# A change to a kernel

A Trainium2 kernel in raw Bass. Each change is traced through the code before it is run; then its result is given, and at the end why.

## The inputs

From the reference program:

~~~python
kernel_name = 'mk_gnn_resnorm_d1_gnn_r32_4e9b6c'
_drawn_inputs = setup_inputs
def setup_inputs(seed: int=0):
    np.random.seed(seed)
    _w = jnp.asarray
    def _rec_inputs():
        import jax
        import jax.numpy as jnp
        _gk = jax.random.key(seed)
        x = -0.000202 + 1 * jax.random.normal(jax.random.fold_in(_gk, 1), (3125, 128), jnp.float32)
        _s = jax.random.randint(jax.random.fold_in(_gk, 2), (25000,), 0, 3125, jnp.int32)
        _d = jax.random.randint(jax.random.fold_in(_gk, 3), (25000,), 0, 3125, jnp.int32)
        _loop = jnp.arange(3125, dtype=jnp.int32)
        src = jnp.concatenate([_s, _d, _loop])
        dst = jnp.concatenate([_d, _s, _loop])
        _o = jnp.argsort(dst, stable=True)
        src = src[_o]
        dst = dst[_o]
        edge_attr_128 = -8.513e-05 + 0.999844 * jax.random.normal(jax.random.fold_in(_gk, 12), (53125, 128), jnp.float32)
        return (x, src, dst, edge_attr_128)
    x, src, dst, edge_attr_128 = _rec_inputs()
    def _L0_gnn_setup():
        import jax, jax.numpy as jnp
        import numpy as np
        N_NODES = 50000
        N_EDGES = 20000
        EMB = 128
        BN_EPS = 1e-05
        key = jax.random.key(seed)
        ks = jax.random.split(key, 8)
        node_feat = jax.random.normal(ks[0], (N_NODES, EMB), dtype=jnp.float32)
        edge_feat = jax.random.normal(ks[1], (N_EDGES, EMB), dtype=jnp.float32)
        src = jax.random.randint(ks[2], (N_EDGES,), 0, N_NODES, dtype=jnp.int64)
        dst = jax.random.randint(ks[3], (N_EDGES,), 0, N_NODES, dtype=jnp.int64)
        eps = jnp.zeros((1,), dtype=jnp.float32)
        W1 = jax.random.normal(ks[4], (EMB, 2 * EMB), dtype=jnp.float32) * (1.0 / np.sqrt(EMB))
        b1 = jnp.zeros((2 * EMB,), dtype=jnp.float32)
        gamma = jnp.ones((2 * EMB,), dtype=jnp.float32)
        beta = jnp.zeros((2 * EMB,), dtype=jnp.float32)
        W2 = jax.random.normal(ks[5], (2 * EMB, EMB), dtype=jnp.float32) * (1.0 / np.sqrt(2 * EMB))
        b2 = jnp.zeros((EMB,), dtype=jnp.float32)
        return {'node_feat': node_feat, 'edge_feat': edge_feat, 'src': src, 'dst': dst, 'eps': eps, 'W1': W1, 'b1': b1, 'gamma': gamma, 'beta': beta, 'W2': W2, 'b2': b2}
    _L0_gnn_all = _L0_gnn_setup()
    _L0_gnn_in = {k: v for k, v in _L0_gnn_all.items() if k in ('eps', 'W1', 'b1', 'gamma', 'beta', 'W2', 'b2')}
    del _L0_gnn_all
    return {'x': x, 'src': src, 'dst': dst, 'edge_attr_128': edge_attr_128, 'L0_gnn_eps': _L0_gnn_in['eps'], 'L0_gnn_W1': _L0_gnn_in['W1'], 'L0_gnn_b1': _L0_gnn_in['b1'], 'L0_gnn_gamma': _L0_gnn_in['gamma'], 'L0_gnn_beta': _L0_gnn_in['beta'], 'L0_gnn_W2': _L0_gnn_in['W2'], 'L0_gnn_b2': _L0_gnn_in['b2']}
def setup_inputs(seed=0):
    import zlib
    import numpy as np
    out = dict(_drawn_inputs(seed))
    spreads = {'L0_gnn_b1': (0.0, 0.1),
     'L0_gnn_gamma': (1.0, 0.2),
     'L0_gnn_beta': (0.0, 0.1),
     'L0_gnn_b2': (0.0, 0.1)}
    factors = {}
    for name, (base, spread) in spreads.items():
        noise = np.random.default_rng([zlib.crc32(name.encode()), seed]).standard_normal(out[name].shape)
        drawn = base * np.exp(spread * noise) if base else spread * noise
        out[name] = jnp.asarray(drawn.astype(out[name].dtype))
    for name, factor in factors.items():
        out[name] = (out[name] * factor).astype(out[name].dtype)
    return out
~~~

## The kernel

This version passes the check below. Parts that the changes do not touch are left out, as marked.

~~~python
from contextlib import ExitStack
import concourse.bass as bass
from concourse import mybir
ALU = mybir.AluOpType
ACT = mybir.ActivationFunctionType
AX_X = mybir.AxisListType.X
F32 = mybir.dt.float32
F16 = mybir.dt.float16
BF16 = mybir.dt.bfloat16
I32 = mybir.dt.int32
U32 = mybir.dt.uint32
P = 128
BANK = 512
LN_EPS = 1e-5
BN_EPS = 1e-5
ROWS = 2
GROUP = P * ROWS
WIN = 20
CHUNK = 3
STEPS_A = 11
ORDER = "CGCGCGCCGCGCGCCG"
A_C = ORDER.count("C")
A_G = ORDER.count("G")
HALF = 4
B_G = 5
RING = 4
RING_C = 3
SPARE = 120
PAD = 8192
PARTS = 3
def gnn_layer(nc, x, src, dst, edge, eps, w1, b1, gamma, beta, w2, b2, out):
    N, D = x.shape
    E = src.shape[0]
    H = w1.shape[1]
    HH = H // P
    NT = -(-N // P)
    NL = N - (NT - 1) * P
    NB = -(-N // BANK)
    Q = -(-E // (2 * GROUP))
    QW = 2 * GROUP
    QL = E - (Q - 1) * QW
    G = 2 * Q
    GL = E - (G - 1) * GROUP
    T = G * ROWS
    GC = STEPS_A * A_C
    STEPS_B = NT // B_G
    GF = A_G
    CHUNKS = A_C // CHUNK
    STEP_W = A_C + A_G
    WA = GF
    WB = WA + STEPS_A * STEP_W
    CB = 2 * -(-(GC * GROUP * N // E + SPARE // 2 + WIN) // 8)
    CNT = 4 * CB
    KEYS = NT * WIN
    HJ = 2 * ROWS
    assert D == P and H == HH * P and GL > 0 and Q <= P and 4 * Q <= BANK and QW - QL <= GL
    assert NT % B_G == 0 and WB + NT == G and KEYS <= BANK and CB <= BANK and NT == 4 * (NB - 1) + 1
    assert A_C == CHUNKS * CHUNK and A_C % RING_C == 0 and STEP_W % RING == 0 and HALF < B_G <= A_G
    place_c = [p for p in range(STEP_W) if ORDER[p] == "C"]
    place_g = [p for p in range(STEP_W) if ORDER[p] == "G"]
    def halves(n):
        return (0, HALF), (HALF, n)
    def width(b):
        return min(BANK, N - b * BANK)
    def rows_of(t):
        return NL if t == NT - 1 else P
    x_main = x[0:(NT - 1) * P, :].rearrange("(t p) d -> p t d", p=P)
    out_v = out[0:(NT - 1) * P, :].rearrange("(t p) d -> p t d", p=P)
    with ExitStack() as ctx:
        def sb(name, shape, dt=F32):
            return ctx.enter_context(nc.sbuf_tensor(name, shape, dt))
        def sem(name):
            return ctx.enter_context(nc.semaphore(name))
        big = sb("big", [P, NT * CNT // 2])
        at = [0]
        def part(n):
            v = big[:, at[0]:at[0] + n]
            at[0] += n
            assert at[0] <= NT * CNT // 2
            return v
        cnt = big[:, :].bitcast(F16).rearrange("p (t n) -> p t n", t=NT)
        cnt32 = big[:, :].rearrange("p (t n) -> p t n", t=NT)
        hT = part(HH * N).rearrange("p (h n) -> p h n", h=HH)
        yN = part(NT * D).rearrange("p (t d) -> p t d", d=D)
        oN = part(NT * D).rearrange("p (t d) -> p t d", d=D)
        hit_all = part(NB * BANK).rearrange("p (b n) -> p b n", b=NB)
        msg = part(ROWS * D).rearrange("p (j d) -> p j d", d=D)
        at[0] = 0
        srcf, dstf, dstm, keyf, lof = (part(QW)[0:Q, :] for _ in range(5))
        hiq, loq = (part(QW)[0:Q, :].bitcast(I32) for _ in range(2))
        xr = part(NT * D).rearrange("p (t d) -> p t d", d=D)
        at[0] = 0
        xN = sb("xN", [P, NT, D])
        xp = sb("xp", [P, NT, PARTS, D], BF16)
        aggT = sb("aggT", [P, N + WIN])
        w1_sb = sb("w1_sb", [P, H])
        w2_sb = sb("w2_sb", [P, HH, D])
        col = sb("col", [P, 3, HH])
        row = sb("row", [1, D + 1])
        ones = sb("ones", [P, P])
        zeros = sb("zeros", [P, P])
        diff = sb("diff", [P, P])
        ident = sb("ident", [P, P])
        iota_w = sb("iota_w", [P, HALF * ROWS, WIN])
        iota_k = sb("iota_k", [P, KEYS], F16)
        iota_b = sb("iota_b", [P, BANK])
        b2e = sb("b2e", [P, D + 1])
# ... lines 108 to 112 left out
        high = sb("high", [P, G])
        lowi = sb("lowi", [P, G], I32)
        gaps = sb("gaps", [P, 3, G])
        most = sb("most", [P, 4])
# ... lines 117 to 119 left out
        dcol = sb("dcol", [P, Q, HJ])
        rel = sb("rel", [P, T + 2 * B_G])
        key = sb("key", [P, T])
        nlo = sb("nlo", [P, Q, HJ])
        srci = sb("srci", [P, Q, HJ], I32)
        idx = sb("idx", [P, 2, HALF * ROWS], I32)
        ebuf = sb("ebuf", [P, CHUNKS, CHUNK, ROWS * D])
        erest = sb("erest", [P, CHUNKS, CHUNK, ROWS * D])
        elast = sb("elast", [P, CHUNKS, CHUNK, ROWS * D], BF16)
        egat = sb("egat", [P, A_G, ROWS * D])
        grow = sb("grow", [P, ROWS, D])
        hit = sb("hit", [P, CHUNKS, CHUNK * ROWS, WIN], BF16)
        hit_f = sb("hit_f", [P, A_G, ROWS, WIN])
        hit_k = sb("hit_k", [P, RING_C, ROWS, KEYS], F16)
        far = sb("far", [P, ROWS, P], F16)
        hit_l = sb("hit_l", [P, RING_C, ROWS, P], F16)
        bst = sb("bst", [P, HH, NB, 6])
        bag = sb("bag", [P, HH, 2])
# ... lines 138 to 150 left out
        ps = ctx.enter_context(nc.psum_tensor("ps", [P, 8, BANK], F32))
        SUMS = RING
# ... lines 153 to 182 left out
        s_hg = sem("s_hg")
# ... lines 184 to 186 left out
        s_cw = sem("s_cw")
        s_cc = sem("s_cc")
# ... lines 189 to 224 left out
        def upper(v):
            return v.bitcast(BF16).rearrange("p (c two) -> p c two", two=2)[:, :, 1]
# ... lines 227 to 234 left out
        def _(sp):
# ... lines 236 to 244 left out
                def group(g):
                    sp.dma_start(ebuf[:, 0, 0, :], edge_g[:, g, :]).then_inc(s_ge, 16)
# ... lines 247 to 254 left out
            with sp.Else():
                def chunk(c, a):
                    sp.dma_start(ebuf[:, a, :, :], edge_g[:, bass.ds(c * CHUNK, CHUNK), :]).then_inc(s_edge[a], 16)
                def slot(g, k):
                    sp.dma_start(egat[:, k, :], edge_g[:, bass.ds(g, 1), :].rearrange("p a c -> p (a c)")
                                 ).then_inc(s_eg[k], 16)
# ... lines 261 to 268 left out
                with sp.Fori(1, STEPS_A) as i:
                    for w in range(STEP_W):
                        if ORDER[w] == "G":
                            k = place_g.index(w)
                            sp.wait_ge(s_win, i * STEP_W + (WA - STEP_W + w + 1))
                            slot(i * A_G + (g0 + k), k)
                        elif place_c.index(w) % CHUNK == CHUNK - 1:
                            a = place_c.index(w) // CHUNK
                            sp.wait_ge(s_win, i * STEP_W + (WA - STEP_W + w + 1))
                            chunk(i * CHUNKS + a, a)
                gb = g0 + STEPS_A * A_G
                for k in range(B_G):
                    sp.wait_ge(s_win, WB - STEP_W + place_g[k] + 1)
                    slot(gb + k, k)
                with sp.Fori(1, STEPS_B - 1) as i:
                    for k in range(B_G):
                        sp.wait_ge(s_win, i * B_G + (WB - B_G + k + 1))
                        slot(i * B_G + (gb + k), k)
                for k in range(B_G - 1):
                    sp.wait_ge(s_win, G - 2 * B_G + k + 1)
                    slot(G - B_G + k, k)
                sp.wait_ge(s_win, G - B_G)
                sp.dma_start(egat[tail_r:tail_r + 1, B_G - 1, 0:D], tail_1).then_inc(s_tail, 16)
                sp.dma_start(egat[0:tail_r, B_G - 1, :], tail_v).then_inc(s_tail, 16)
                sp.wait_ge(s_tail, 32)
                sp.sem_inc(s_eg[B_G - 1], 16)
        @block.gpsimd
        def _(pool):
# ... lines 297 to 306 left out
            pool.wait_ge(s_flag, 1)
            flag = pool.value_load(wide[0:1, 0:1], min_val=0, max_val=1)
            src_c = srci[:, :, :].rearrange("p q k -> p (q k)")
            def gather(to, ix, op=ALU.bypass):
                pool.sem_inc(s_go, 1)
                return nc.gpsimd.indirect_dma_start(to, None, x[:, :], bass.IndirectOffsetOnAxis(ap=ix, axis=0),
                                                    compute_op=op)
            with pool.If(flag != 0):
                with pool.Fori(0, G) as g:
                    pool.wait_ge(s_gm, g * 2)
                    nc.gpsimd.tensor_copy(idx[:, 0, 0:ROWS], src_c[:, bass.ds(g * ROWS, ROWS)]).then_inc(s_gx, 1)
                    pool.wait_ge(s_gx, g + 1)
                    for j in range(ROWS):
                        gather(grow[:, j, :], idx[:, 0, j:j + 1]).then_inc(s_gg, 16)
                    pool.wait_ge(s_gg, g * 32 + 32)
            with pool.Else():
                def stage(g, a, n, count):
                    nc.gpsimd.tensor_copy(idx[:, a, 0:n * ROWS], src_c[:, bass.ds(g * ROWS, n * ROWS)]).then_inc(s_ix, 1)
                    pool.wait_ge(s_ix, count)
                def rows(a, k, loaded):
                    pool.wait_ge(s_eg[k], loaded)
                    for j in range(ROWS):
                        n = (k - a * HALF) * ROWS + j
                        gather(egat[:, k, j * D:(j + 1) * D], idx[:, a, n:n + 1], ALU.add).then_inc(s_gat[k], 16)
                def landed(k, done):
                    pool.wait_ge(s_gat[k], done * 16 * ROWS)
                for a, (k0, k1) in enumerate(halves(GF)):
                    stage(GC + k0, a, k1 - k0, a + 1)
                for a, (k0, k1) in enumerate(halves(GF)):
                    for k in range(k0, k1):
                        rows(a, k, 16)
                g0 = GC + GF
                with pool.Fori(1, STEPS_A + 1) as i:
                    for a, (k0, k1) in enumerate(halves(A_G)):
                        for k in range(k0, k1):
                            landed(k, i)
                        stage(i * A_G + (g0 - A_G + k0), a, k1 - k0, i * 2 + (a + 1))
                        for k in range(k0, k1):
                            rows(a, k, i * 16 + 16)
                for k in range(B_G, A_G):
                    landed(k, 1 + STEPS_A)
                gb = g0 + STEPS_A * A_G
                with pool.Fori(1 + STEPS_A, 1 + STEPS_A + STEPS_B) as i:
                    for a, (k0, k1) in enumerate(halves(B_G)):
                        for k in range(k0, k1):
                            landed(k, i)
                        stage(i * B_G + (gb - (1 + STEPS_A) * B_G + k0), a, k1 - k0, i * 2 + (a + 1))
                        for k in range(k0, k1):
                            rows(a, k, i * 16 + 16)
            pool.wait_ge(s_xt, NB)
            pool.wait_ge(s_xp, 1)
            pool.wait_ge(s_xr, 1)
            pool.wait_ge(s_e1, 2)
            nc.gpsimd.tensor_tensor(xN[:, :, :], xN[:, :, :], b2e[:, 0:D].unsqueeze(1).to_broadcast([P, NT, D]),
                                    ALU.add).then_inc(s_xb, 1)
        @block.scalar
        def _(act):
            act.dma_start(xN[:, 0:NT - 1, :], x_main).then_inc(s_x, 16)
            act.wait_ge(s_xz, 1)
            act.dma_start(xN[0:NL, NT - 1, :], x[(NT - 1) * P:N, :]).then_inc(s_x, 16)
            act.dma_start(row[0:1, 0:D], b2.unsqueeze(0)).then_inc(s_w, 16)
            act.dma_start(row[0:1, D:D + 1], eps.unsqueeze(0)).then_inc(s_w, 16)
            act.dma_start(w1_sb[:, :], w1).then_inc(s_w, 16)
            act.dma_start(w2_sb[:, :, :], w2.rearrange("(h p) d -> p h d", p=P)).then_inc(s_w, 16)
            for k, v in enumerate((b1, gamma, beta)):
                act.dma_start(col[:, k, :], v.rearrange("(h p) -> p h", p=P),
                              allow_slow_non_contiguous=True).then_inc(s_w, 16)
            act.wait_ge(s_cst, 2)
            nc.scalar.activation(warm[0:1, 0:1], ones[0:1, 0:1], ACT.Sqrt).then_inc(s_r0, 1)
            act.wait_ge(s_e1, 2)
            for b in range(NB):
                act.wait_ge(s_xt, b + 1)
                nc.scalar.activation(aggT[:, b * BANK:b * BANK + width(b)], ps[:, b % 2, 0:width(b)], ACT.Copy,
                                     scale=b2e[:, D:D + 1]).then_inc(s_xs, 1)
            act.wait_ge(s_flag, 1)
            flag = act.value_load(wide[0:1, 0:1], min_val=0, max_val=1)
            with act.If(flag == 0):
                def places(c, r, made):
                    for j in range(ROWS):
                        if j == 0:
                            act.wait_ge(s_hl, made)
                        last = nc.scalar.activation(far[:, j, :], iota_k[:, 0:P], ACT.Abs,
                                                    bias=nlo_c[:, bass.ds(c * ROWS + j, 1)])
                    last.then_inc(s_far, 1)
                    act.wait_ge(s_far, made)
                    nc.scalar.activation(hit_l[:, r, :, :], far[:, :, :], ACT.Relu, bias=ones[:, 0:1],
                                         scale=-1.0).then_inc(s_hl, 1)
                nc.scalar.activation(xp[:, :, 0, :], hi_x, ACT.Copy).then_inc(s_xp, 1)
                act.wait_ge(s_xr, 1)
                nc.scalar.activation(xp[:, :, 1, :], hi_r, ACT.Copy).then_inc(s_xp, 1)
                nlo_c = nlo[:, :, :].rearrange("p q k -> p (q k)")
                act.wait_ge(s_rel, 5)
                for c in range(RING_C - 1):
                    places(c, c, c + 1)
                with act.Fori(0, STEPS_A) as i:
                    for m in range(A_C):
                        c_next = i * A_C + (m + RING_C - 1)
                        act.wait_ge(s_cw, i * A_C + (m + RING_C))
                        places(c_next, (m + RING_C - 1) % RING_C, i * A_C + (m + RING_C))
                        first = act.value_load(lowi[0:1, bass.ds(i * A_C + m, 1)], min_val=0, max_val=CNT - WIN)
                        act.wait_ge(s_cw, i * A_C + (m + 1 + RING_C))
                        act.wait_ge(s_cc, i * A_C + (m + 1))
                        nc.scalar.activation(cnt[:, :, bass.ds(first + 1, WIN - 1)],
                                             ps[:, m % RING_C, 0:KEYS].rearrange("p (t n) -> p t n", n=WIN)[:, :, 1:WIN],
                                             ACT.Copy).then_inc(s_cc, 1)
            for b in range(NB):
                for h in range(HH):
                    n = b * HH + h
                    act.wait_ge(s_h, n + 1)
                    nc.scalar.activation(hT[:, h, b * BANK:b * BANK + width(b)], ps[:, n % 4, 0:width(b)],
                                         ACT.Identity, bias=col[:, 0, h:h + 1]).then_inc(s_hd, 1)
            act.wait_ge(s_bn, HH)
            nc.scalar.activation(sd[:, :], bag[:, :, 1], ACT.Sqrt, bias=epsc[:, 0:1]).then_inc(s_sd, 1)
            act.wait_ge(s_sc, 4)
            for b in range(NB):
                hb = hT[:, 0, b * BANK:b * BANK + width(b)]
                nc.scalar.activation(hb, hb, ACT.Relu, scale=scl[:, 0:1], bias=sft[:, 0:1]).then_inc(s_ra, 1)
            for b in range(NB):
                t0, t1 = 4 * b, min(4 * b + 4, NT)
                r = rows_of(t1 - 1)
                act.wait_ge(s_lg, t1)
                nc.scalar.activation(lsd[0:r, t0:t1], lag[0:r, t0:t1, 1], ACT.Sqrt,
                                     bias=epsc[0:r, 1:2]).then_inc(s_ls, 1)
                act.wait_ge(s_ln, b + 1)
                for t in range(t0, t1):
                    nc.scalar.activation(oN[0:r, t, :], yN[0:r, t, :], ACT.Identity, scale=lrs[0:r, t:t + 1],
                                         bias=lnb[0:r, t:t + 1]).then_inc(s_o, 1)
                act.wait_ge(s_o, t1)
                if t1 < NT:
                    act.dma_start(out_v[:, t0:t1, :], oN[:, t0:t1, :]).then_inc(s_out, 16)
                else:
                    act.dma_start(out[(NT - 1) * P:N, :], oN[0:NL, NT - 1, :]).then_inc(s_out, 16)
            act.wait_ge(s_out, 16 * NB)
        @block.tensor
        def _(pe):
            pe.wait_ge(s_cst, 2)
            pe.wait_ge(s_endd, 4)
            nc.tensor.matmul(ps[:, 2, 0:4 * Q], ones[0:Q, :], endd[:, :, :].rearrange("q k r -> q (k r)"),
                             start=True, stop=True).then_inc(s_bc, 1)
            pe.wait_ge(s_id, 1)
            for n, (a, need, count) in enumerate(((srcf, s_qs, 2), (dstm, s_q, 3), (keyf, s_q, 4), (lof, s_qs, 5))):
                pe.wait_ge(need, count)
                v = a.rearrange("q (h p j) -> q h j p", h=2, j=ROWS)
                for k in range(HJ):
                    last = nc.tensor.transpose(ps[:, 3 + n, k * Q:(k + 1) * Q], v[:, k // ROWS, k % ROWS, :],
                                               ident[0:Q, 0:Q])
                last.then_inc(s_turn, 1)
            pe.wait_ge(s_w, 112)
            nc.tensor.matmul(ps[:, 7, 0:D + 1], ones[0:1, :], row[0:1, :], start=True, stop=True).then_inc(s_b2e, 1)
            pe.wait_ge(s_x, 32)
            for b in range(NB):
                if b >= 2:
                    pe.wait_ge(s_xs, b - 1)
                for t in range(4 * b, min(4 * b + 4, NT)):
                    r = rows_of(t)
                    k = (t - 4 * b) * P
                    last = nc.tensor.transpose(ps[:, b % 2, k:k + r], xN[0:r, t, :], ident[0:r, 0:r])
                last.then_inc(s_xt, 1)
            pe.wait_ge(s_flag, 1)
            flag = pe.value_load(wide[0:1, 0:1], min_val=0, max_val=1)
            pe.wait_ge(s_xs, NB)
            pe.wait_ge(s_gz, 1)
            pe.wait_ge(s_rel, 5)
            with pe.If(flag != 0):
                pe.wait_ge(s_cst, 5)
                for b in range(NB):
                    last = nc.tensor.matmul(ps[:, b, :], zeros[:, :], iota_b[:, :], start=True, stop=False,
                                            skip_group_check=True)
                last.then_inc(s_gp, 1)
                with pe.Fori(0, G) as g:
                    for j in range(ROWS):
                        pe.wait_ge(s_gh, g * ROWS + j + 1)
                        for b in range(NB):
                            last = nc.tensor.matmul(ps[:, b, :], msg[:, j, :], hit_all[:, b, :], start=False,
                                                    stop=False, skip_group_check=True)
                        last.then_inc(s_gp, 1)
                for b in range(NB):
                    last = nc.tensor.matmul(ps[:, b, :], zeros[:, :], iota_b[:, :], start=False, stop=True,
                                            skip_group_check=True)
                last.then_inc(s_gp, 1)
                pe.wait_ge(s_agg, NB)
            with pe.Else():
                def edge_parts(v, rows_e, rest, last_part, h, start, stop):
                    for n, e in enumerate((upper(rows_e), upper(rest), last_part)):
                        last = nc.tensor.matmul(v, e, h, start=(start and n == 0), stop=(stop and n == 2))
                    return last
                def gathered(w, bank, k, landed):
                    pe.wait_ge(s_acc, w + 1)
                    pe.wait_ge(s_gat[k], landed)
                    for j in range(ROWS):
                        last = nc.tensor.matmul(ps[:, SUMS + bank, 0:WIN], egat[:, k, j * D:(j + 1) * D],
                                                hit_f[:, k, j, :], start=(j == 0), stop=(j == ROWS - 1))
                    last.then_inc(s_win, 1)
                for k in range(GF):
                    if k % HALF == 0:
                        pe.wait_ge(s_hg, k // HALF + 1)
                    gathered(k, k % RING, k, 16 * ROWS)
                with pe.Fori(0, STEPS_A) as i:
                    for w in range(STEP_W):
                        n = i * STEP_W + (WA + w)
                        bank = (WA + w) % RING
                        if ORDER[w] == "G":
                            k = place_g.index(w)
                            if k % HALF == 0:
                                pe.wait_ge(s_hg, i * 2 + (k // HALF + 3))
                            gathered(n, bank, k, i * (16 * ROWS) + 2 * 16 * ROWS)
                            continue
# ... lines 514 to 528 left out
                        last.then_inc(s_win, 1)
                        pe.wait_ge(s_hk, i * A_C + (m + 1))
                        pe.wait_ge(s_hl, i * A_C + (m + 2))
                        pe.wait_ge(s_ca, i * A_C + (m + 1))
                        for j in range(ROWS):
                            last = nc.tensor.matmul(ps[:, m % RING_C, 0:KEYS], hit_l[:, m % RING_C, j, :],
                                                    hit_k[:, m % RING_C, j, :], start=(j == 0), stop=(j == ROWS - 1))
                        last.then_inc(s_cw, 1)
                pe.wait_ge(s_xp, PARTS)
                pe.wait_ge(s_ca, GC + RING_C)
                for b in range(4):
                    nc.tensor.matmul(ps[:, b, 0:CB], zeros[:, 0:P].bitcast(BF16)[:, 0:P], cnt[:, 0, b * CB:(b + 1) * CB],
                                     start=True, stop=False, skip_group_check=True)
                with pe.Fori(0, STEPS_B) as i:
                    for k in range(B_G):
# ... lines 544 to 549 left out
                        if k % HALF == 0:
                            pe.wait_ge(s_hg, i * 2 + (2 * STEPS_A + k // HALF + 3))
                        pe.wait_ge(s_acc, i * B_G + (WB + k + RING))
                        gathered(i * B_G + (WB + k), k % RING, k, i * (16 * ROWS) + (2 + STEPS_A) * 16 * ROWS)
                for b in range(4):
                    last = nc.tensor.matmul(ps[:, b, 0:CB], zeros[:, 0:P].bitcast(BF16)[:, 0:P], cnt[:, 0, b * CB:(b + 1) * CB],
                                            start=False, stop=True, skip_group_check=True)
                last.then_inc(s_cw, 1)
                pe.wait_ge(s_agg, NB)
            for b in range(NB):
# ... lines 560 to 581 left out
        def _(dve):
# ... lines 583 to 585 left out
            nc.vector.tensor_scalar(ident[:, :], diff[:, :], 0.0, None, ALU.is_equal).then_inc(s_id, 1)
            nc.vector.memset(rel[:, T:T + 2 * B_G], -1.0).then_inc(s_rel, 1)
            nc.vector.memset(epsc[:, 0:1], BN_EPS).then_inc(s_id, 1)
            nc.vector.memset(epsc[:, 1:2], LN_EPS).then_inc(s_id, 1)
            nc.vector.memset(aggT[:, N:N + WIN], 0.0).then_inc(s_id, 1)
            dve.wait_ge(s_idx, 48)
            nc.vector.tensor_copy(dstf, dstq[:, :]).then_inc(s_q, 1)
# ... lines 593 to 613 left out
            dve.wait_ge(s_low, 2)
            nc.vector.tensor_copy(lowi[:, :], low[:, :]).then_inc(s_lowi, 1)
            nc.vector.tensor_tensor(gaps[:, 0, :], high[:, :], low[:, :], ALU.subtract).then_inc(s_low, 1)
            nc.vector.tensor_tensor(gaps[:, 1, 0:G - 1], low[:, 1:G], high[:, 0:G - 1], ALU.subtract).then_inc(s_low, 1)
# ... lines 618 to 634 left out
            dve.wait_ge(s_turn, 1)
            nc.vector.tensor_copy(srci[:, :, :], ps[:, 3, 0:T].rearrange("p (k q) -> p q k", q=Q)).then_inc(s_rel, 1)
            dve.wait_ge(s_rel, 2)
            dve.wait_ge(s_bad, 9)
# ... lines 639 to 648 left out
            dve.wait_ge(s_turn, 2)
            nc.vector.tensor_copy(dcol[:, :, :], ps[:, 4, 0:T].rearrange("p (k q) -> p q k", q=Q)).then_inc(s_dc, 1)
            dve.wait_ge(s_dc, 1)
            nc.vector.tensor_tensor(rel[:, 0:T].rearrange("p (g j) -> p g j", j=ROWS),
# ... lines 653 to 655 left out
            key_v = key[:, :].rearrange("p (q k) -> p q k", k=HJ)
            nc.vector.tensor_copy(key_v, ps[:, 5, 0:T].rearrange("p (k q) -> p q k", q=Q)).then_inc(s_dc, 1)
            dve.wait_ge(s_dc, 2)
            key_v = key[:, :].rearrange("p (g j) -> p g j", j=ROWS)
# ... lines 660 to 663 left out
            dve.wait_ge(s_b2e, 1)
            nc.vector.tensor_copy(b2e[:, :], ps[:, 7, 0:D + 1]).then_inc(s_e1, 1)
            dve.wait_ge(s_e1, 1)
            nc.vector.tensor_scalar(b2e[:, D:D + 1], b2e[:, D:D + 1], 1.0, None, ALU.add).then_inc(s_e1, 1)
# ... lines 668 to 670 left out
            dve.wait_ge(s_x, 32)
            flag = dve.value_load(wide[0:1, 0:1], min_val=0, max_val=1)
            with dve.If(flag != 0):
                dc = dcol[:, :, :].rearrange("p q k -> p (q k)")
                with dve.Fori(0, G) as g:
                    dve.wait_ge(s_ge, g * 16 + 16)
                    dve.wait_ge(s_gg, g * 32 + 32)
                    for j in range(ROWS):
# ... lines 679 to 681 left out
                        for b in range(NB):
                            last = nc.vector.tensor_scalar(hit_all[:, b, :], iota_b[:, :], float(b * BANK),
                                                           dc[:, bass.ds(g * ROWS + j, 1)], ALU.add, ALU.is_equal)
                        dve.wait_ge(s_gm, g * ROWS + (j + 1))
                        last.then_inc(s_gh, 1)
                dve.wait_ge(s_gp, G * ROWS + 2)
                for b in range(NB):
                    v = aggT[:, b * BANK:b * BANK + width(b)]
                    nc.vector.tensor_tensor(v, v, ps[:, b, 0:width(b)], ALU.add).then_inc(s_agg, 1)
            with dve.Else():
                def hits(g, to, n):
                    r = rel[:, bass.ds(g * ROWS, n * ROWS)]
                    return nc.vector.tensor_tensor(to, iota_w[:, 0:n * ROWS, :],
                                                   r.unsqueeze(2).to_broadcast([P, n * ROWS, WIN]), ALU.is_equal)
                def hits_c(c, a):
                    hits(c * CHUNK, hit[:, a, :, :], CHUNK).then_inc(s_hc, 1)
                def hits_g(g, half, n):
                    k0, k1 = halves(n)[half]
                    hits(g + k0, hit_f[:, k0:k1, :, :].rearrange("p k j n -> p (k j) n"), k1 - k0).then_inc(s_hg, 1)
                def hits_k(c, r):
                    for j in range(ROWS):
                        last = nc.vector.tensor_scalar(hit_k[:, r, j, :], iota_k[:, :], key[:, bass.ds(c * ROWS + j, 1)],
                                                       None, ALU.is_equal)
                    last.then_inc(s_hk, 1)
                def flat(v):
                    return v.rearrange("p k d -> p (k d)")
                def rest_c(a, landed):
                    dve.wait_ge(s_edge[a], landed)
                    e = flat(ebuf[:, a, :, :])
                    nc.vector.tensor_tensor(flat(erest[:, a, :, :]), e, upper(e), ALU.subtract).then_inc(s_er, 1)
                def last_c(a, made):
                    e = flat(erest[:, a, :, :])
                    dve.wait_ge(s_er, made)
                    nc.vector.tensor_tensor(flat(elast[:, a, :, :]), e, upper(e), ALU.subtract).then_inc(s_ec, 1)
                def add_window(w, bank, g, most_v=N - 1):
                    first = dve.value_load(lowi[0:1, bass.ds(g, 1)], min_val=0, max_val=most_v)
                    dve.wait_ge(s_win, w + 1)
                    dve.wait_ge(s_acc, w + RING)
                    v = aggT[:, bass.ds(first, WIN)]
                    nc.vector.tensor_tensor(v, v, ps[:, SUMS + bank, 0:WIN], ALU.add).then_inc(s_acc, 1)
                    return first
                def add_first(c, r, first):
                    dve.wait_ge(s_cc, c + 2)
                    v = cnt[:, :, bass.ds(first, 1)]
                    nc.vector.tensor_tensor(v, v, ps[:, r, 0:KEYS].rearrange("p (t n) -> p t n", n=WIN)[:, :, 0:1],
                                            ALU.add).then_inc(s_ca, 1)
                g0 = GC + GF
                gb = g0 + STEPS_A * A_G
                nc.vector.memset(tick[:, 1:2], 0.0).then_inc(s_acc, RING)
                for half in range(2):
                    hits_g(GC, half, GF)
                nc.vector.tensor_tensor(xr, xN[:, :, :], hi_x, ALU.subtract).then_inc(s_xr, 1)
                dve.wait_ge(s_xr, 1)
                nc.vector.tensor_tensor(xp[:, :, 2, :], xr, hi_r, ALU.subtract).then_inc(s_xp, 1)
                for k in range(HALF):
                    add_window(k, k % RING, GC + k)
                rest_c(0, 16)
                hits_c(0, 0)
                last_c(0, 1)
                hits_g(g0, 0, A_G)
                nc.vector.memset(tick[:, 3:4], 0.0).then_inc(s_cc, 1)
                nc.vector.memset(tick[:, 0:1], 0.0).then_inc(s_hl, 1)
                for c in range(2):
                    hits_k(c, c)
                dve.wait_ge(s_xp, PARTS)
                nc.vector.memset(cnt32[:, :, 0:1], 0.0).then_inc(s_ca, RING_C)
                nc.vector.memset(cnt32[:, :, (CNT - SPARE) // 2:CNT // 2], 0.0).then_inc(s_cw, RING_C)
                for k in range(HALF, GF):
                    add_window(k, k % RING, GC + k)
                hits_g(g0, 1, A_G)
                def step_a(i, last_step):
                    firsts = []
                    for w in range(STEP_W):
                        n = i * STEP_W + (WA + w)
                        bank = (WA + w) % RING
                        if ORDER[w] == "G":
                            k = place_g.index(w)
                            add_window(n, bank, i * A_G + (g0 + k))
                            if k == HALF - 1:
                                hits_g(i * A_G + (g0 + A_G), 0, A_G)
                            if k == A_G - 1:
                                hits_g(i * A_G + (g0 + A_G), 1, A_G)
                            continue
                        m = place_c.index(w)
                        dve.wait_ge(s_cw, i * A_C + (m + RING_C))
                        hits_k(i * A_C + (m + 2), (m + 2) % RING_C)
                        firsts.append(add_window(n, bank, i * A_C + m, CNT - WIN))
                        if m >= 1:
                            add_first(i * A_C + (m - 1), (m - 1) % RING_C, firsts[m - 1])
                        a = m // CHUNK + 1
                        c = i * CHUNKS + a
                        if last_step and a == CHUNKS:
                            continue
                        if m % CHUNK == 0:
                            rest_c(a % CHUNKS, i * 16 + 16 * (1 + a // CHUNKS))
                        if m % CHUNK == 1:
                            last_c(a % CHUNKS, c + 1)
                            hits_c(c, a % CHUNKS)
                    add_first(i * A_C + (A_C - 1), (A_C - 1) % RING_C, firsts[A_C - 1])
                with dve.Fori(0, STEPS_A - 1) as i:
                    step_a(i, False)
                step_a(STEPS_A - 1, True)
                with dve.Fori(0, STEPS_B) as i:
                    for k in range(B_G):
                        add_window(i * B_G + (WB + k), k % RING, i * B_G + (gb + k))
                        if k == HALF - 1:
                            hits_g(i * B_G + (gb + B_G), 0, B_G)
                        if k == B_G - 1:
                            hits_g(i * B_G + (gb + B_G), 1, B_G)
                dve.wait_ge(s_acc, G + RING)
                dve.wait_ge(s_cw, GC + RING_C + 1)
                ready = 0
                for b in range(4):
                    v = aggT[:, b * CB:(b + 1) * CB]
                    last = nc.vector.tensor_tensor(v, v, ps[:, b, 0:CB], ALU.add)
                    blocks = NB if b == 3 else (b + 1) * CB // BANK
                    if blocks > ready:
                        last.then_inc(s_agg, blocks - ready)
                        ready = blocks
            for b in range(NB):
                for h in range(HH):
                    dve.wait_ge(s_hd, b * HH + h + 1)
                    nc.vector.bn_stats(bst[:, h, b, :], hT[:, h, b * BANK:b * BANK + width(b)]).then_inc(s_bst, 1)
            dve.wait_ge(s_bst, NB * HH)
            for h in range(HH):
                nc.vector.bn_aggr(bag[:, h, :], bst[:, h, :, :].rearrange("p b s -> p (b s)")).then_inc(s_bn, 1)
            dve.wait_ge(s_sd, 1)
            nc.vector.reciprocal(rsd[:, :], sd[:, :]).then_inc(s_sc, 1)
            dve.wait_ge(s_sc, 1)
            nc.vector.tensor_tensor(scl[:, :], rsd[:, :], col[:, 1, :], ALU.mult).then_inc(s_sc, 1)
            dve.wait_ge(s_sc, 2)
            nc.vector.tensor_tensor(ms[:, :], bag[:, :, 0], scl[:, :], ALU.mult).then_inc(s_sc, 1)
            dve.wait_ge(s_sc, 3)
            nc.vector.tensor_tensor(sft[:, :], col[:, 2, :], ms[:, :], ALU.subtract).then_inc(s_sc, 1)
            dve.wait_ge(s_sc, 4)
            for b in range(NB):
                r = rl[:, b % 2, 0:width(b)]
                hb = hT[:, 1, b * BANK:b * BANK + width(b)]
                if b >= 2:
                    dve.wait_ge(s_rv, b - 1)
                nc.vector.tensor_scalar(r, hb, scl[:, 1:2], sft[:, 1:2], ALU.mult, ALU.add).then_inc(s_rt, 1)
                dve.wait_ge(s_rt, b + 1)
                nc.vector.tensor_scalar(hb, r, 0.0, None, ALU.max).then_inc(s_rv, 1)
            dve.wait_ge(s_xb, 1)
            for b in range(NB):
                t0, t1 = 4 * b, min(4 * b + 4, NT)
                r = rows_of(t1 - 1)
                dve.wait_ge(s_y, b + 1)
                nc.vector.tensor_tensor(yN[0:r, t0:t1, :], ps[0:r, b % 4, 0:(t1 - t0) * D].rearrange("p (t d) -> p t d", d=D),
                                        xN[0:r, t0:t1, :], ALU.add).then_inc(s_yc, 1)
                dve.wait_ge(s_yc, b + 1)
# ... lines 833 to 844 left out
_INS = ["x", "src", "dst", "edge_attr_128", "L0_gnn_eps", "L0_gnn_W1", "L0_gnn_b1", "L0_gnn_gamma",
        "L0_gnn_beta", "L0_gnn_W2", "L0_gnn_b2"]
def kernel(**inputs):
# ... lines 848 to 853 left out
    for name in _INS:
        a = _np.ascontiguousarray(inputs[name])
        arrays[f"in_{name}_dram"] = a
        args.append(nc.dram_tensor(f"in_{name}_dram", a.shape, _mybir.dt.from_np(a.dtype), kind="ExternalInput").ap())
    out = nc.dram_tensor("out_0_dram", tuple(inputs["x"].shape), _mybir.dt.float32, kind="ExternalOutput").ap()
# ... lines 859 to 862 left out
~~~

## The check

Each version is built for the chip and then run in the instruction-level simulator with its race detector on. The run must end, and the outputs must be finite and agree with the reference within bounds. A version can fail by a data race, a semaphore race, a deadlock, NaN or inf, wrong values, a read of memory that it has not written, or a refusal by the build. The simulator fills memory that was never written with NaN and refuses most reads of bytes that still belong to an earlier tile.

## Change 1, to the kernel above

~~~diff
--- before.py
+++ after.py
@@ -18,7 +18,8 @@
 WIN = 20
 CHUNK = 3
 STEPS_A = 11
-ORDER = "CGCGCGCCGCGCGCCG"
+ORDER = "CGCGCCGCGCCGCCGG"
+LAG = 2
 A_C = ORDER.count("C")
 A_G = ORDER.count("G")
 HALF = 4
@@ -56,6 +57,7 @@
     assert D == P and H == HH * P and GL > 0 and Q <= P and 4 * Q <= BANK and QW - QL <= GL
     assert NT % B_G == 0 and WB + NT == G and KEYS <= BANK and CB <= BANK and NT == 4 * (NB - 1) + 1
     assert A_C == CHUNKS * CHUNK and A_C % RING_C == 0 and STEP_W % RING == 0 and HALF < B_G <= A_G
+    assert ORDER[-LAG:] == "G" * LAG
     place_c = [p for p in range(STEP_W) if ORDER[p] == "C"]
     place_g = [p for p in range(STEP_W) if ORDER[p] == "G"]
     def halves(n):
@@ -391,6 +393,13 @@
                     act.wait_ge(s_far, made)
                     nc.scalar.activation(hit_l[:, r, :, :], far[:, :, :], ACT.Relu, bias=ones[:, 0:1],
                                          scale=-1.0).then_inc(s_hl, 1)
+                def store(i, m):
+                    first = act.value_load(lowi[0:1, bass.ds(i * A_C + m, 1)], min_val=0, max_val=CNT - WIN)
+                    act.wait_ge(s_cw, i * A_C + (m + 1 + RING_C))
+                    act.wait_ge(s_cc, i * A_C + (m + 1))
+                    nc.scalar.activation(cnt[:, :, bass.ds(first + 1, WIN - 1)],
+                                         ps[:, m % RING_C, 0:KEYS].rearrange("p (t n) -> p t n", n=WIN)[:, :, 1:WIN],
+                                         ACT.Copy).then_inc(s_cc, 1)
                 nc.scalar.activation(xp[:, :, 0, :], hi_x, ACT.Copy).then_inc(s_xp, 1)
                 act.wait_ge(s_xr, 1)
                 nc.scalar.activation(xp[:, :, 1, :], hi_r, ACT.Copy).then_inc(s_xp, 1)
@@ -400,15 +409,11 @@
                     places(c, c, c + 1)
                 with act.Fori(0, STEPS_A) as i:
                     for m in range(A_C):
-                        c_next = i * A_C + (m + RING_C - 1)
+                        if m >= 1:
+                            store(i, m - 1)
                         act.wait_ge(s_cw, i * A_C + (m + RING_C))
-                        places(c_next, (m + RING_C - 1) % RING_C, i * A_C + (m + RING_C))
-                        first = act.value_load(lowi[0:1, bass.ds(i * A_C + m, 1)], min_val=0, max_val=CNT - WIN)
-                        act.wait_ge(s_cw, i * A_C + (m + 1 + RING_C))
-                        act.wait_ge(s_cc, i * A_C + (m + 1))
-                        nc.scalar.activation(cnt[:, :, bass.ds(first + 1, WIN - 1)],
-                                             ps[:, m % RING_C, 0:KEYS].rearrange("p (t n) -> p t n", n=WIN)[:, :, 1:WIN],
-                                             ACT.Copy).then_inc(s_cc, 1)
+                        places(i * A_C + (m + RING_C - 1), (m + RING_C - 1) % RING_C, i * A_C + (m + RING_C))
+                    store(i, A_C - 1)
             for b in range(NB):
                 for h in range(HH):
                     n = b * HH + h
@@ -746,28 +751,36 @@
                 dve.wait_ge(s_xp, PARTS)
                 nc.vector.memset(cnt32[:, :, 0:1], 0.0).then_inc(s_ca, RING_C)
                 nc.vector.memset(cnt32[:, :, (CNT - SPARE) // 2:CNT // 2], 0.0).then_inc(s_cw, RING_C)
-                for k in range(HALF, GF):
+                for k in range(HALF, GF - LAG):
                     add_window(k, k % RING, GC + k)
-                hits_g(g0, 1, A_G)
+                def add_late(i, w, firsts):
+                    n, bank = i * STEP_W + (WA + w), (WA + w) % RING
+                    if ORDER[w] == "G":
+                        k = place_g.index(w % STEP_W)
+                        add_window(n, bank, i * A_G + (g0 + k - (A_G if w < 0 else 0)))
+                    else:
+                        m = place_c.index(w)
+                        firsts[m] = add_window(n, bank, i * A_C + m, CNT - WIN)
                 def step_a(i, last_step):
-                    firsts = []
+                    firsts = {}
                     for w in range(STEP_W):
-                        n = i * STEP_W + (WA + w)
-                        bank = (WA + w) % RING
+                        if ORDER[w] == "C":
+                            m = place_c.index(w)
+                            dve.wait_ge(s_cw, i * A_C + (m + RING_C))
+                            hits_k(i * A_C + (m + 2), (m + 2) % RING_C)
+                        add_late(i, w - LAG, firsts)
                         if ORDER[w] == "G":
                             k = place_g.index(w)
-                            add_window(n, bank, i * A_G + (g0 + k))
-                            if k == HALF - 1:
+                            if k == HALF and not last_step:
                                 hits_g(i * A_G + (g0 + A_G), 0, A_G)
-                            if k == A_G - 1:
-                                hits_g(i * A_G + (g0 + A_G), 1, A_G)
+                            if w >= STEP_W - LAG:
+                                m = A_C + w - STEP_W
+                                add_first(i * A_C + m, m % RING_C, firsts[m])
                             continue
-                        m = place_c.index(w)
-                        dve.wait_ge(s_cw, i * A_C + (m + RING_C))
-                        hits_k(i * A_C + (m + 2), (m + 2) % RING_C)
-                        firsts.append(add_window(n, bank, i * A_C + m, CNT - WIN))
-                        if m >= 1:
-                            add_first(i * A_C + (m - 1), (m - 1) % RING_C, firsts[m - 1])
+                        if m >= LAG:
+                            add_first(i * A_C + (m - LAG), (m - LAG) % RING_C, firsts[m - LAG])
+                        if m == 0:
+                            hits_g(i * A_G + g0, 1, A_G)
                         a = m // CHUNK + 1
                         c = i * CHUNKS + a
                         if last_step and a == CHUNKS:
@@ -777,10 +790,13 @@
                         if m % CHUNK == 1:
                             last_c(a % CHUNKS, c + 1)
                             hits_c(c, a % CHUNKS)
-                    add_first(i * A_C + (A_C - 1), (A_C - 1) % RING_C, firsts[A_C - 1])
                 with dve.Fori(0, STEPS_A - 1) as i:
                     step_a(i, False)
                 step_a(STEPS_A - 1, True)
+                for w in range(STEP_W - LAG, STEP_W):
+                    add_late(STEPS_A - 1, w, {})
+                for half in range(2):
+                    hits_g(gb, half, B_G)
                 with dve.Fori(0, STEPS_B) as i:
                     for k in range(B_G):
                         add_window(i * B_G + (WB + k), k % RING, i * B_G + (gb + k))
~~~

### Trace

1. Hunks in order.
 - ORDER becomes "CGCGCCGCGCCGCCGG"; LAG = 2 is new.
 - An assert checks the last two letters.
 - ACT: the store into `cnt` becomes `store(i, m)`, touching `lowi`, `s_cw`, `s_cc` and PSUM banks 0-2.
 - ACT loop: `store(i, m - 1)` comes before `places` of m; `store(i, A_C - 1)` closes the step.
 - DVE prologue: windows 4..GF-LAG-1 only; `hits_g(g0, 1, A_G)` is removed from there.
 - DVE `step_a`: `add_late` lags by two windows, `add_first` by two counts; `hits_g` half 0 moves to k == HALF, half 1 to m == 0 (`hit_f`, `s_hg`).
 - After the steps: two late adds and two `hits_g(gb, half, B_G)`.

2. Constants. C stands at 0,2,4,5,7,9,10,12,13, so A_C = 9. G stands at 1,3,6,8,11,14,15, so A_G = 7. STEP_W = 16, GF = WA = 7, WB = 7 + 176 = 183. The counts equal the old ones, 9 % 3 = 0, 16 % 4 = 0, and the string ends in "GG". The asserts hold.

3. ACT. Does the reordered loop block or overwrite `hit_l`? `s_cw` starts at 3 and count c raises it to c+4. `store` of c waits for c+4, so count c is complete. `places(c+2)` writes slot (c-1)%3 after `s_cw` >= c+3, so count c-1 has finished reading it. Count c on PE asks `s_hl` >= c+2, which `places(c)` gives, two counts earlier. For c = 0, `places` 0 and 1 precede the loop. At the last trip, c = 98, `store` waits for 102, and PE reaches it. ACT waits on nothing that lags on DVE. Closed by these counts.

4. `cnt` columns. Could `store(c)` clash with the later `add_first(c-1)`? The store writes columns low_c+1 onward; `add_first(c-1)` touches column low_{c-1}, which in sorted order is not above low_c. `add_first(c)` waits `s_cc` >= c+2, so stores 0..c are complete. No byte overlaps with stores c+1 or c+2. The bank is safe too: count c+3 waits `s_ca` >= c+4, given by `add_first(c)`. Closed.

5. Late window numbering. The prologue adds windows 0..4. Step 0, w = 0 calls `add_late(0, -2)`: ORDER[-2] is G, index(14) = 5, n = 7-2 = 5, bank 1, group g0+5-7 = GC+5. This matches prologue window 5. w = 1 gives window 6, bank 2. w = 2 gives window 7, a C. The last step ends at w = 13, then the tail adds 14 and 15, n = 181 and 182, before WB = 183. `s_acc` >= w+4 is met in this sequence.

6. Deadlock by lag? PE window n needs the add of n-4. At position w, DVE has added through w-3 when it waits for count m-1, whose place is at most w-1 and which needs the add of w-5. `add_first(m-4)`, needed by count m-1, ran by the place of count m-2. At w = 14, `add_first(7)` needs count 7 (place 12); at w = 15, `add_first(8)` needs count 8 (place 13). These do not depend on later DVE work. No cycle appears in the printed lines; PE lines 514-528 are left out.

7. `s_hg` totals. Prologue 2, then half 0 of g0 gives 3. Step i half 1 gives 2i+4, half 0 of the next step 2i+5 = 2(i+1)+3. PE asks 2i+3 at k = 0 and 2i+4 at k = 4. After eleven steps the count is 24; the tail gives 25 and 26, and PE step B asks 25 and 26. Matches.

8. `hit_f` half 0. At k == 4 (w = 11), `add_late(9)` has just completed its wait on `s_win`, and k = 3 sits at w = 8. Slots 0..3 are therefore read out before `hits_g(..., 0, A_G)` writes. Closed by `dve.wait_ge(s_win, w + 1)`.

9. `hit_f` half 1. Is slot k = 6 free when overwritten? `halves(7)[1]` is (4, 7), so `hits_g(i * A_G + g0, 1, A_G)` writes `hit_f[:, 4:7]`, slots 4, 5 and 6. It runs at w = 0, where m == 0. Before it in that pass stand `dve.wait_ge(s_cw, i * A_C + RING_C)`, `hits_k` and `add_late(i, -2, firsts)`.
 Step 0: `add_late` waits `s_win` >= 6, so windows 0..5 are finished. Window 6, the prologue's k = 6, reads `hit_f[:, 6, j, :]` in `gathered(6, 2, 6, 32)`. Its add, `add_late(0, -1)`, which would wait `s_win` >= 7, comes only at w = 1, after the write.

10. Does another wait order it? `s_cw` >= 3 is met at i = 0 by DVE's own memset. PE's window 6 waits `s_hg` >= 2 and `s_gat[6]` >= 32; neither holds DVE back. At i = 1, `s_cw` >= 12 means count 8, at place 13, while the reading window stands at place 15; `s_win` covers place 14 only. `add_first(8)` likewise reaches only count 8. The same gap recurs each step through i = 10. The Trainium skill's overview says engines run in parallel and synchronise only through semaphores, so nothing orders PE's read of slot 6 before DVE's write.

11. Effect. PE's window 6 also waits for its gather into `egat[:, 6]`, so it can trail window 5; the new hits of group g0+6 could then replace those of GC+6. The old code wrote half 1 only after `add_window` of k = 6, whose wait on `s_win` closed this; that order went with the removed lines. It is an unordered write against a read on every schedule, even where the values happen to survive.

12. Remaining places. Slots of `hit`, `erest` and `elast` are rewritten late enough: at m = 6 (w = 10) slot 0 was last read at place 4, and windows through place 8 are added. In the tail, `hits_g(gb, half, B_G)` writes slots 0..4, last read at place 11, after windows 14 and 15 are added. Closed.

13. Weighing. Counts, banks and numbering agree, and no deadlock shows. The fault is DVE's write of `hit_f[:, 6]` at m == 0 against PE's read in the previous k = 6 window, first met at step 0. Wrong values are a possible consequence; the missing order is present on every schedule. A data race is expected to be reported.

Verdict before the run: it fails with a data race (chance of passing: 4 in 100).

### Result

The version failed with a data race.

~~~text
RaceCondition: Single-core race (core 0)
WRITE(hit_f) without proper synchronization with prior op READ(hit_f) which is PE instruction #56, but this WRITE is only synchronized with PE instructions through #55.
Prior Instruction I-1337 :  PE Matmult wait:S[s_gat6]>=32 out=[dt.float32@ps_set+3072:[[4096, 128], [1, 20]]] in=[dt.float32@hit_f_set+240:[[280, 128], [1, 20]], dt.float32@egat_set+1536:[[1792, 128], [1, 128]]] start_tensor_calc=True stop_tensor_calc=False tile_size=(128, 128) tile_position=(0, 0) 
Current Instruction I-2333 : DVE TensorTensor out=[dt.float32@hit_f_set+160:[[280, 128], [1, 120]]] in=[dt.float32@iota_w_set:[[160, 128], [1, 120]], dt.float32@rel_set:R[DVE_tmp_2340][[426, 128], [1, 6], [0, 20]]] op=AluOpType.is_equal  update:S[s_hg]++1
~~~

## Trying a fix

Steps 9 to 11 found this fault. The WRITE at `hit_f` 160 spans 120 floats, slots 4 to 6; PE #56 reads 240, slot 6, for window 6 (`s_gat6`), while DVE has waited only through #55. Half 1 must follow `add_late(i, -1, firsts)`, which runs at place 1.

~~~diff
--- before.py
+++ after.py
@@ -772,4 +772,6 @@
                         if ORDER[w] == "G":
                             k = place_g.index(w)
+                            if k == 0:
+                                hits_g(i * A_G + g0, 1, A_G)
                             if k == HALF and not last_step:
                                 hits_g(i * A_G + (g0 + A_G), 0, A_G)
@@ -780,6 +782,4 @@
                         if m >= LAG:
                             add_first(i * A_C + (m - LAG), (m - LAG) % RING_C, firsts[m - LAG])
-                        if m == 0:
-                            hits_g(i * A_G + g0, 1, A_G)
                         a = m // CHUNK + 1
                         c = i * CHUNKS + a
~~~

At place 1 the late add waits for the previous k = 6 window, so slots 4 to 6 are free in every step. PE needs the new half only at place 11, and the `s_hg` increments keep their order and total, so no deadlock is expected. Half 0 and the tail already follow the adds of their readers. The remaining risk is a second fault hidden by the first, perhaps around the left-out PE lines or `cnt`. Chance of passing: 88 in 100.

The patched version passed the check.

The run confirms the patched version in the simulator; it was not run on a chip. The patch cures the fault: the half-1 write now follows a late add that was already there, and no wait is added. It gives up only starting those hits at place 0, ahead of that add; the lag of two stays. Both hunks are one move, tested together. No other printed place needs mending.

## Why change 1 failed

The rule is that a write into a ring's slots must be ordered after every earlier read of those slots; here a wait that covers the window of slot 6, the latest of them on PE, would do it. That engines are ordered only by semaphores is the Trainium skill's overview; the missing wait is in the code. Before the change, `add_window` of k = 6 stood ahead of each half-1 rewrite that covers slot 6; only the first fill, `hits_g(GC, half, GF)`, had no earlier reader. A chip could let new hits replace slot 6 before PE reads it and corrupt the sums (not run).

The trace in hindsight. The verdict before the run was right, and step 9 decided it. Step 10 rightly excluded the other waits.

Step 3's "ACT waits on nothing that lags on DVE" holds for direct waits only: `s_cw` is raised by PE counts that wait on `s_ca`, which the lagged `add_first` raises, and step 6 covers that chain. Recounted: `s_hg` reaches 24 after eleven steps, then 25 and 26; the late windows are 181 and 182; `store` of c = 98 waits for 102.

The patched version's pass bears out steps 4, 6 and 7 in the simulator, since its numbering and lag are unchanged. Steps 6 and 12 rest partly on PE lines left out, which step 6 says and step 12 does not. The recurrence through i = 10 in step 10 follows from the code, not from the message.

To carry over. When a change delays the waits that retire a ring's reads, recount for each write into the ring which window reads its slots last, and check that the writer has already waited for that window or for something ordered after it.
